# A change to a kernel

A Trainium2 kernel in Tile for eight cores. Each change is traced through the code before it is run; then its result is given, and at the end why.

## The inputs

From the reference program:

~~~python
kernel_name = 'mk_early_fusion_d1_tok_img512_r4_610bca'
~~~

The reference program's inputs, by name, type and shape, before any split over the cores:

~~~text
x: bfloat16 [64, 3, 96, 96]
txt: bfloat16 [64, 77, 128]
L0_tok_W_main: bfloat16 [64, 768]
L0_tok_b_main: bfloat16 [64]
L0_tok_W_sx: bfloat16 [16, 768]
L0_tok_b_sx: bfloat16 [16]
L0_tok_W_sy: bfloat16 [16, 768]
L0_tok_b_sy: bfloat16 [16]
L0_tok_ln_g: bfloat16 [128]
L0_tok_ln_b: bfloat16 [128]
L0_attn_Wq: bfloat16 [128, 512]
L0_attn_Wkv: bfloat16 [128, 1024]
L0_attn_Wo: bfloat16 [512, 128]
L0_attn_bo: bfloat16 [128]
L0_ffn_gate_w: bfloat16 [16, 128]
L0_ffn_expert_bias: bfloat16 [16]
L0_ffn_shared_gate_up: bfloat16 [256, 128]
L0_ffn_shared_down: bfloat16 [128, 128]
L0_ffn_expert_gate_up: bfloat16 [16, 256, 128]
L0_ffn_expert_down: bfloat16 [16, 128, 128]
~~~

## The kernel

This version passes the check below.

~~~python
from concourse import mybir
import concourse.bass as bass
ALU = mybir.AluOpType
ACT = mybir.ActivationFunctionType
BF = mybir.dt.bfloat16
HF = mybir.dt.float16
F32 = mybir.dt.float32
AX = mybir.AxisListType
CORES = ("core_a", "core_b", "hbm")
S = 113
NI = 36
NT = 77
H4 = 4 * S
EPS = 1e-5
def input_shard_spec():
    return {"x": (CORES, None, None, None), "txt": (CORES, None, None)}
def kernel(tc, ins, outs):
    nc = tc.nc
    V, A, P, T = nc.vector, nc.scalar, nc.gpsimd, nc.tensor
    out = outs[0]
    ET = mybir.EngineType
    with tc.sbuf_pool(name="cst", bufs=1) as cst, tc.sbuf_pool(name="wk", bufs=2) as wk, \
            tc.psum_pool(name="ps", bufs=1) as ps, \
            tc.manual_schedule(engines={ET.PE, ET.Activation, ET.DVE, ET.Pool}):
        mm = lambda shape, dt, name: ps.tile(shape, dt, name=name, tag="mm", bufs=2)
        pair = lambda tag, name, rows=128: ps.tile([rows, 2, 512], F32, name=name, tag=tag)
        idf = cst.tile([128, 128], F32, name="idf")
        P.memset(idf[:], 0.0)
        P.affine_select(out=idf[:], in_=idf[:], compare_op=ALU.not_equal, fill=1.0, base=0,
                        pattern=[[-1, 128]], channel_multiplier=1)
        xs = cst.tile([96, 3, 8, 96], BF, name="xs")
        xsrc = ins["x"].rearrange("b c (h p) w -> c h b (p w)", p=8)
        xeng = [nc.sync, nc.scalar, nc.sync]
        txs = cst.tile([NT, 8, 128], BF, name="txs")
        wst = cst.tile([128, 48, 16], BF, name="wst")
        om = cst.tile([128, 128], BF, name="om")
        V.memset(om[:], 1.0 / 128)
        wsr = cst.tile([128, 48, 16], BF, name="wsr")
        mk1 = cst.tile([128, 1], F32, name="mk1")
        mk2 = cst.tile([128, 1], F32, name="mk2")
        for c in range(3):
            dst = xs[:, c].rearrange("q p w -> q (p w)")
            xeng[c].dma_start(out=dst, in_=xsrc[c])
        nc.scalar.dma_start(out=txs[:], in_=ins["txt"].rearrange("b s d -> (b s) d").rearrange("(p j) d -> p j d", j=8))
        A.preload_act_table_set("natural_log_exp_and_others")
        wsx = ins["L0_tok_W_sx"].rearrange("o (c x) -> o c x", x=16)
        wsy = ins["L0_tok_W_sy"].rearrange("o (c x) -> o c x", x=16)
        nc.sync.dma_start(out=wst[0:64], in_=ins["L0_tok_W_main"].rearrange("o (c x) -> o c x", x=16))
        P.dma_start(out=wst[96:128], in_=wsy.unsqueeze(0).to_broadcast([2, 16, 48, 16]))
        P.dma_start(out=wsr[64:96], in_=wsx.unsqueeze(0).to_broadcast([2, 16, 48, 16]))
        P.memset(mk1[:], 1.0)
        P.memset(mk2[:], 1.0)
        P.affine_select(out=mk1[:], in_=mk1[:], compare_op=ALU.is_ge, fill=0.0, base=79, pattern=[[0, 1]], channel_multiplier=-1)
        P.affine_select(out=mk2[:], in_=mk2[:], compare_op=ALU.is_ge, fill=0.0, base=-80, pattern=[[0, 1]], channel_multiplier=1)
        wq = cst.tile([128, 512], BF, name="wq")
        wkv = cst.tile([128, 1024], BF, name="wkv")
        wo = cst.tile([128, 4, 128], BF, name="wo")
        nc.sync.dma_start(out=wkv[:], in_=ins["L0_attn_Wkv"][:, :])
        nc.sync.dma_start(out=wq[:], in_=ins["L0_attn_Wq"][:, :])
        vecb = cst.tile([128, 4], BF, name="vecb")
        col = lambda n: ins[n].rearrange("(o u) -> o u", u=1)
        P.dma_start(out=vecb[0:64, 0:1], in_=col("L0_tok_b_main"))
        P.dma_start(out=vecb[64:96, 0:1], in_=col("L0_tok_b_sx").unsqueeze(0).to_broadcast([2, 16, 1]))
        P.dma_start(out=vecb[96:128, 0:1], in_=col("L0_tok_b_sy").unsqueeze(0).to_broadcast([2, 16, 1]))
        P.dma_start(out=vecb[:, 1:2], in_=col("L0_tok_ln_g"))
        P.dma_start(out=vecb[:, 2:3], in_=col("L0_tok_ln_b"))
        P.dma_start(out=vecb[:, 3:4], in_=col("L0_attn_bo"))
        nc.sync.dma_start(out=wo[:], in_=ins["L0_attn_Wo"].rearrange("(c p) d -> p c d", p=128))
        ebias = cst.tile([S, 16], BF, name="ebias")
        nc.sync.dma_start(out=ebias[:], in_=ins["L0_ffn_expert_bias"].rearrange("(u e) -> u e", u=1).to_broadcast([S, 16]))
        gwT = cst.tile([128, 1, 16], BF, name="gwT")
        guT = cst.tile([128, 1, 17 * 256], BF, name="guT")
        dnT = cst.tile([128, 1, 17 * 128], BF, name="dnT")
        nc.sync.dma_start_transpose(out=gwT[:], in_=ins["L0_ffn_gate_w"][:, :])
        nc.sync.dma_start_transpose(out=guT[:, :, 4096:4352], in_=ins["L0_ffn_shared_gate_up"][:, :])
        nc.sync.dma_start_transpose(out=dnT[:, :, 2048:2176], in_=ins["L0_ffn_shared_down"][:, :])
        nc.sync.dma_start_transpose(out=guT[:, :, 0:4096], in_=ins["L0_ffn_expert_gate_up"].rearrange("e f d -> (e f) d"))
        nc.sync.dma_start_transpose(out=dnT[:, :, 0:2048], in_=ins["L0_ffn_expert_down"].rearrange("e f d -> (e f) d"))
        selfW = cst.tile([128, 3, 2, 128], BF, name="selfW")
        nX = cst.tile([128, 3, 2, 64], BF, name="nX")
        nY = cst.tile([128, 3, 64], BF, name="nY")
        idb = cst.tile([128, 128], BF, name="idb")
        cm = cst.tile([128, 128], BF, name="cm")
        epsc = cst.tile([128, 1], F32, name="epsc")
        V.memset(epsc[:], EPS)
        V.memset(selfW[:, :, :, 96:128], 0.0)
        V.memset(nX[:, :, :, 16:48], 0.0)
        V.memset(nY[:, :, 16:48], 0.0)
        V.tensor_copy(idb[:], idf[:])
        V.tensor_scalar(cm[:], idf[:], -1.0 / 128, None, ALU.add)
        hT = cst.tile([128, 8, S], HF, name="hT")
        hnT = cst.tile([128, 8, S], HF, name="hnT")
        h2T = cst.tile([128, 8, S], HF, name="h2T")
        xnT = cst.tile([128, 8, S], HF, name="xnT")
        qT = cst.tile([128, 4, 8, S], HF, name="qT")
        kT = cst.tile([128, 4, 8, S], HF, name="kT")
        oT = cst.tile([128, 4, 8, S], BF, name="oT")
        XT = cst.tile([128, 3, 2, 288], BF, name="XT")
        vsb = cst.tile([S, 8, 8, 65], HF, name="vsb")
        idh = cst.tile([128, 128], HF, name="idh")
        sel = cst.tile([128, 4, S], BF, name="sel")
        sel4 = cst.tile([128, 4], BF, name="sel4")
        nmz = [cst.tile([S, 2, 64], BF, name="nmz%d" % i) for i in range(2)]
        vec = cst.tile([128, 4], F32, name="vec")
        gcm = cst.tile([128, 128], HF, name="gcm")
        wrm = pair("o", "wrm")
        def warm(n):
            for _ in range(n):
                T.matmul(wrm[:, 0, 0:128], om[:], om[:], start=True, stop=True)
        warm(24)
        xps = []
        for c in range(3):
            xr = wk.tile([96, 6, 8, 16], BF, name="xr", tag="xr", bufs=3)
            V.tensor_copy(xr[:].rearrange("p w y x -> p y w x"), xs[:, c].rearrange("p y (w x) -> p y w x", x=16))
            xp = ps.tile([128, 6, 12, 8], BF, name="xp", tag=("s1", "s2", "mm")[c], bufs=2 if c == 2 else 1)
            for w in range(6):
                T.transpose(xp[:, w].rearrange("p a b -> p (a b)"), xr[:, w].rearrange("p y x -> p (y x)"), idb[0:96, 0:96])
            dst = XT[:, c].rearrange("p s (b h w) -> p s w h b", w=6, h=6)
            src = xp[:].rearrange("p w (h s) b -> p s w h b", s=2)
            xps.append((dst, src))
            warm(2)
        tp = mm([128, 8, 78], BF, "tp")
        for b in range(8):
            T.transpose(tp[:, b, 0:NT], txs[:, b, :], idb[0:NT, 0:NT])
        for c in range(2):
            A.activation(xps[c][0][:, 1], xps[c][1][:, 1], ACT.Copy)
            V.tensor_copy(xps[c][0][:, 0], xps[c][1][:, 0])
        txT = cst.tile([128, 616], HF, name="txT")
        V.tensor_copy(txT[:].rearrange("p (r j) -> p j r", j=8), tp[:, :, 0:NT])
        V.tensor_scalar(wst[64:96, :, 8:16], wsr[64:96, :, 0:8], mk1[64:96], None, ALU.mult)
        V.tensor_scalar(wst[64:96, :, 0:8], wsr[64:96, :, 8:16], mk2[64:96], None, ALU.mult)
        A.activation(xps[2][0][:, 1], xps[2][1][:, 1], ACT.Copy)
        V.tensor_copy(xps[2][0][:, 0], xps[2][1][:, 0])
        wt = mm([128, 3, 2, 128], BF, "wt")
        warm(2)
        for k in range(6):
            T.transpose(wt[:, k // 2, k % 2, :], wst[:, k * 8:(k + 1) * 8, :].rearrange("p a b -> p (a b)"), idb[:])
        A.activation(selfW[:, :, :, 0:96], wt[:, :, :, 0:96], ACT.Copy)
        V.tensor_copy(selfW[:, :, 1, 96:112], wt[:, :, 0, 96:112])
        V.tensor_copy(selfW[:, :, 0, 112:128], wt[:, :, 1, 112:128])
        V.tensor_copy(nX[:, :, :, 0:16], wt[:, :, :, 80:96])
        V.tensor_copy(nX[:, :, :, 48:64], wt[:, :, :, 64:80])
        V.tensor_copy(nY[:, :, 0:16], wt[:, :, 1, 96:112])
        V.tensor_copy(nY[:, :, 48:64], wt[:, :, 0, 112:128])
        P.tensor_copy(vec[:], vecb[:])
        P.tensor_scalar(gcm[:], cm[:], vec[:, 1:2], None, ALU.mult)
        P.memset(vsb[:, :, :, 64:65], 1.0)
        P.tensor_tensor(sel4[:], idf[:, 0:4], idf[:, 64:68], ALU.add)
        P.tensor_copy(sel[:], sel4[:].unsqueeze(2).to_broadcast([128, 4, S]))
        for i in range(2):
            P.memset(nmz[i][:], 0.0)
        P.tensor_copy(idh[:], idf[:])
        sel16 = cst.tile([16, 4, 128], BF, name="sel16")
        P.tensor_copy(sel16[:], idf[0:16, 0:4].unsqueeze(2).to_broadcast([16, 4, 128]))
        P.tensor_copy(hT[:, :, NI:S], txT[:].rearrange("p (b s) -> p b s", b=8))
        cent = pair("s1", "cent")
        for hf in range(2):
            T.matmul(cent[:, hf, 0:308], cm[:], txT[:, hf * 308:hf * 308 + 308], start=True, stop=True)
        sqt = wk.tile([128, 2, 308], BF, name="sqt", bufs=1)
        A.activation(sqt[:], cent[:, :, 0:308], ACT.Square)
        tok = mm([128, 512], F32, "tok")
        k = 0
        for c in range(3):
            for s in range(2):
                T.matmul(tok[:, 0:288], selfW[:, c, s, :], XT[:, c, s, :], start=(k == 0), stop=False, skip_group_check=True)
                k += 1
        vart = pair("s2", "vart")
        for hf in range(2):
            T.matmul(vart[:, hf, 0:308], om[:], sqt[:, hf, :], start=True, stop=True)
        rst = wk.tile([128, 2, 308], F32, name="rst", bufs=1)
        A.activation(rst[:], vart[:, :, 0:308], ACT.Ln, bias=epsc[:])
        A.activation(rst[:], rst[:], ACT.Exp, scale=-0.5)
        tx = tok[:, 0:288].rearrange("p (r w) -> p r w", w=6)
        ty = tok[:, 0:288].rearrange("p (b r) -> p b r", b=8)
        for c in range(3):
            xx = XT[:, c].rearrange("p s (r w) -> p s r w", w=6)
            xy = XT[:, c].rearrange("p s (b r) -> p s b r", b=8)
            T.matmul(tx[64:96, :, 0:5], nX[:, c, 0, 0:32], xx[:, 0, :, 1:6], start=False, stop=False, skip_group_check=True)
            T.matmul(ty[96:128, :, 0:30], nY[:, c, 0:32], xy[:, 0, :, 6:36], start=False, stop=False, skip_group_check=True)
            T.matmul(tx[64:96, :, 1:6], nX[:, c, 0, 32:64], xx[:, 0, :, 0:5], start=False, stop=False, skip_group_check=True)
            T.matmul(ty[96:128, :, 6:36], nY[:, c, 32:64], xy[:, 1, :, 0:30], start=False, stop=False, skip_group_check=True)
            T.matmul(tx[64:96, :, 0:5], nX[:, c, 1, 0:32], xx[:, 1, :, 1:6], start=False, stop=False, skip_group_check=True)
            T.matmul(tx[64:96, :, 1:6], nX[:, c, 1, 32:64], xx[:, 1, :, 0:5], start=False, stop=(c == 2), skip_group_check=True)
        tokb = wk.tile([128, 288], HF, name="tokb", bufs=1)
        A.activation(tokb[:], tok[:, 0:288], ACT.Identity, bias=vec[:, 0:1])
        V.tensor_tensor(hnT[:, :, NI:S].rearrange("p (a b) s -> p a b s", a=2),
                        cent[:, :, 0:308].rearrange("p a (b s) -> p a b s", b=4),
                        rst[:].rearrange("p a (b s) -> p a b s", b=4), ALU.mult)
        tags = ("o", "s1", "s2")
        qk_n = [0]
        def qk_txt(c, isq):
            w, dstT = (wq, qT) if isq else (wkv, kT)
            pp = pair(tags[qk_n[0] % 3], "qk")
            qk_n[0] += 1
            for hf in range(2):
                T.matmul(pp[:, hf, 0:308], w[:, c * 128:(c + 1) * 128], hnT[:, hf * 4:hf * 4 + 4, NI:S], start=True, stop=True)
            return (dstT[:, c, :, NI:S].rearrange("p (a b) s -> p a b s", a=2), pp[:, :, 0:308].rearrange("p a (b s) -> p a b s", b=4), isq)
        def qk_img(c2, isq):
            w, dstT = (wq, qT) if isq else (wkv, kT)
            pp = pair(tags[qk_n[0] % 3], "qk")
            qk_n[0] += 1
            for k in range(2):
                c = c2 * 2 + k
                T.matmul(pp[:, k, 0:288], w[:, c * 128:(c + 1) * 128], hnT[:, :, 0:NI], start=True, stop=True)
            return (dstT[:, c2 * 2:c2 * 2 + 2, :, 0:NI], pp[:, :, 0:288].rearrange("p a (b s) -> p a b s", b=8), isq)
        def ev(o, i, isq, act):
            if act:
                A.activation(o, i, ACT.Copy, scale=0.125 if isq else 1.0)
            elif isq:
                V.tensor_scalar(o, i, 0.125, None, ALU.mult)
            else:
                V.tensor_copy(o, i)
        cen1 = mm([128, 512], F32, "cen1")
        T.matmul(cen1[:, 0:288], cm[:], tokb[:], start=True, stop=True)
        sq1 = wk.tile([128, 288], BF, name="sq1", bufs=1)
        A.activation(sq1[:], cen1[:, 0:288], ACT.Square)
        ev(*qk_txt(0, True), False)
        var1 = mm([128, 512], F32, "var1")
        T.matmul(var1[:, 0:288], om[:], sq1[:], start=True, stop=True)
        rs1 = wk.tile([128, 288], F32, name="rs1", bufs=1)
        A.activation(rs1[:], var1[:, 0:288], ACT.Ln, bias=epsc[:])
        A.activation(rs1[:], rs1[:], ACT.Exp, scale=-0.5)
        ev(*qk_txt(0, False), False)
        t1 = wk.tile([128, 288], HF, name="t1", bufs=1)
        q1 = qk_txt(1, True)
        V.tensor_tensor(t1[:], cen1[:, 0:288], rs1[:], ALU.mult)
        ev(*q1, True)
        P.tensor_scalar(hT[:, :, 0:NI], t1[:].rearrange("p (b r) -> p b r", b=8), vec[:, 1:2], vec[:, 2:3], ALU.mult, ALU.add)
        cbp = mm([128, 4], F32, "cbp")
        T.matmul(cbp[:, 0:1], cm[:], vecb[:, 2:3], start=True, stop=True)
        cbv = cst.tile([128, 1], F32, name="cbv")
        V.tensor_copy(cbv[:], cbp[:, 0:1])
        cen2 = mm([128, 512], F32, "cen2")
        T.matmul(cen2[:, 0:288], gcm[:], t1[:], start=True, stop=True)
        sq2 = wk.tile([128, 288], BF, name="sq2", bufs=1)
        A.activation(sq2[:], cen2[:, 0:288], ACT.Square, bias=cbv[:])
        ev(*qk_txt(1, False), False)
        var2 = mm([128, 512], F32, "var2")
        T.matmul(var2[:, 0:288], om[:], sq2[:], start=True, stop=True)
        rs2 = wk.tile([128, 288], F32, name="rs2", bufs=1)
        A.activation(rs2[:], var2[:, 0:288], ACT.Ln, bias=epsc[:])
        A.activation(rs2[:], rs2[:], ACT.Exp, scale=-0.5)
        ev(*qk_txt(2, True), False)
        q2 = qk_txt(2, False)
        V.scalar_tensor_tensor(hnT[:, :, 0:NI], cen2[:, 0:288].rearrange("p (b r) -> p b r", b=8), cbv[:],
                               rs2[:].rearrange("p (b r) -> p b r", b=8), ALU.add, ALU.mult)
        ev(*q2, True)
        ev(*qk_txt(3, True), True)
        ev(*qk_txt(3, False), False)
        for c2 in range(2):
            ev(*qk_img(c2, True), True)
            ev(*qk_img(c2, False), False)
        gdr = [nc.dram_tensor("gdr%d" % i, [16, H4], BF) for i in range(2)]
        Gb = [cst.tile([128, 16, H4], BF, name="Gb%d" % i) for i in range(2)]
        st = {}
        def do_v(b):
            vp = mm([S, 512], F32, "vp")
            T.matmul(vp[:], hnT[:, b, :], wkv[:, 512:1024], start=True, stop=True)
            A.activation(vsb[:, b, :, 0:64], vp[:].rearrange("p (h d) -> p h d", h=8), ACT.Copy)
        def do_s1(b):
            s1 = pair("s1", "s1", S)
            for c in range(4):
                for p in range(2):
                    r = slice(p * 64, p * 64 + 64)
                    T.matmul(s1[:, p, c * S:(c + 1) * S], qT[r, c, b, :], kT[r, c, b, :], start=True, stop=True)
            V.tensor_reduce(nmz[b % 2][:, :, 0:4], s1[:, :, 0:H4].rearrange("p a (c k) -> p a c k", c=4), AX.X, ALU.max, negate=True)
        def do_s2(b):
            s2 = pair("s2", "s2", S)
            for c in range(4):
                for p in range(2):
                    r = slice(p * 64, p * 64 + 64)
                    T.matmul(s2[:, p, c * S:(c + 1) * S], kT[r, c, b, :], qT[r, c, b, :], start=(c == 0), stop=False, skip_group_check=True)
            for c in range(4):
                for p in range(2):
                    r = slice(p * 64, p * 64 + 64)
                    T.matmul(s2[:, p, c * S:(c + 1) * S], sel[r, c, :], st["nms", b][r, :], start=False, stop=(c == 3), skip_group_check=True)
            pt = wk.tile([S, 2, H4], HF, name="pt", tag="pt", bufs=3)
            A.activation(pt[:], s2[:, :, 0:H4], ACT.Exp)
            st["pt", b] = pt
        def do_pv(b):
            o = pair("o", "o", S)
            pt = st["pt", b]
            for c in range(4):
                for p in range(2):
                    T.matmul(o[:, p, c * 65:(c + 1) * 65], pt[:, p, c * S:(c + 1) * S], vsb[:, b, 2 * c + p, :], start=True, stop=True)
            ov = o[:, :, 0:260].rearrange("p a (c d) -> p a c d", c=4)
            rc = wk.tile([S, 2, 4], F32, name="rc", tag="rc")
            V.reciprocal(rc[:], ov[:, :, :, 64])
            on = wk.tile([S, 4, 2, 64], BF, name="on", tag="on")
            V.tensor_tensor(on[:].rearrange("q c p d -> q p c d"), ov[:, :, :, 0:64],
                            rc[:].unsqueeze(3).to_broadcast([S, 2, 4, 64]), ALU.mult)
            st["on", b] = on
        def do_tr(t):
            tr = mm([128, 5, 114], BF, "tr")
            if 0 <= t - 3 < 8:
                for c in range(4):
                    T.transpose(tr[:, c, 0:S], st["on", t - 3][:, c].rearrange("p a d -> p (a d)"), idb[0:S, 0:S])
            if t < 8:
                T.transpose(tr[:, 4, 0:S], nmz[t % 2][:].rearrange("q a z -> q (a z)"), idb[0:S, 0:S])
                nms = wk.tile([128, S], BF, name="nms", tag="nms")
                V.tensor_copy(nms[:], tr[:, 4, 0:S])
                st["nms", t] = nms
            if 0 <= t - 3 < 8:
                A.activation(oT[:, :, t - 3, :], tr[:, 0:4, 0:S], ACT.Copy)
        alloc = lambda tag, name: ps.tile([128, 512], F32, name=name, tag=tag, bufs=2 if tag == "mm" else 1)
        class Group:
            def __init__(self, b0, nb):
                self.bs, self.n, self.nb = slice(b0, b0 + nb), nb * S, nb
                self.id = b0
            def flat(self, t):
                return t[:, self.bs, :].rearrange("p b s -> p (b s)")
            def wo(self, tag):
                self.ap = alloc(tag, "ap_")
                for c in range(4):
                    T.matmul(self.ap[:, 0:self.n], wo[:, c, :], oT[:, c, self.bs, :].rearrange("p b s -> p (b s)"), start=(c == 0), stop=(c == 3))
            def h2(self):
                V.scalar_tensor_tensor(self.flat(h2T), self.ap[:, 0:self.n], vec[:, 3:4], self.flat(hT), ALU.add, ALU.add)
            def cen(self, tag):
                self.ce = alloc(tag, "cen")
                T.matmul(self.ce[:, 0:self.n], cm[:], self.flat(h2T), start=True, stop=True)
            def sq(self):
                self.s = wk.tile([128, self.n], BF, name="sq", tag="sq%d" % self.id, bufs=1)
                A.activation(self.s[:], self.ce[:, 0:self.n], ACT.Square)
            def var(self, tag):
                self.va = alloc(tag, "var")
                T.matmul(self.va[:, 0:self.n], om[:], self.s[:], start=True, stop=True)
            def rs(self):
                self.r = wk.tile([128, self.n], F32, name="rs", tag="rs%d" % self.id, bufs=1)
                A.activation(self.r[:], self.va[:, 0:self.n], ACT.Ln, bias=epsc[:])
                A.activation(self.r[:], self.r[:], ACT.Exp, scale=-0.5)
            def xn(self):
                V.tensor_tensor(self.flat(xnT), self.ce[:, 0:self.n], self.r[:], ALU.mult)
        class Route:
            def __init__(self, hf):
                self.hf = hf
            def logits(self, tag):
                self.lg = alloc(tag, "lg")
                self.lv = self.lg[0:S, 0:64].rearrange("p (j e) -> p j e", j=4)
                for j in range(4):
                    T.matmul(self.lv[:, j, :], xnT[:, self.hf * 4 + j, :], gwT[:, 0, :], start=True, stop=True)
            def sig(self):
                self.af = wk.tile([S, 4, 16], F32, name="af")
                A.activation(self.af[:], self.lv, ACT.Exp, scale=-1.0)
                A.activation(self.af[:], self.af[:], ACT.Ln, bias=1.0)
                A.activation(self.af[:], self.af[:], ACT.Exp, scale=-1.0)
            def pick(self):
                af = self.af
                rsc = wk.tile([S, 4, 16], F32, name="rsc")
                V.tensor_tensor(rsc[:], af[:], ebias[:].unsqueeze(1).to_broadcast([S, 4, 16]), ALU.add)
                m8 = wk.tile([S, 4, 8], F32, name="m8")
                for j in range(4):
                    V.max(m8[:, j, :], rsc[:, j, :])
                gt = wk.tile([S, 4, 16], F32, name="gt")
                V.tensor_tensor(gt[:], rsc[:], m8[:, :, 2:3].to_broadcast([S, 4, 16]), ALU.is_ge)
                self.gt = gt
            def weigh(self):
                gt = self.gt
                V.tensor_tensor(gt[:], gt[:], self.af[:], ALU.mult)
                gs = wk.tile([S, 4], F32, name="gs")
                V.tensor_reduce(gs[:], gt[:], AX.X, ALU.add)
                V.tensor_scalar(gs[:], gs[:], 1e-9, None, ALU.add)
                gr = wk.tile([S, 4], F32, name="gr")
                V.reciprocal(gr[:], gs[:])
                self.gb = wk.tile([S, 4, 16], BF, name="gb")
                V.tensor_tensor(self.gb[:], gt[:], gr[:].unsqueeze(2).to_broadcast([S, 4, 16]), ALU.mult)
            def spread(self):
                gtp = mm([16, 4, 114], BF, "gtp")
                for j in range(4):
                    T.transpose(gtp[:, j, 0:S], self.gb[:, j, :], idb[0:S, 0:S])
                gts = wk.tile([16, H4], BF, name="gts")
                V.tensor_copy(gts[:].rearrange("p (j s) -> p j s", j=4), gtp[:, :, 0:S])
                self.gts = gts
                nc.sync.dma_start(out=gdr[self.hf][:, :], in_=gts[:])
                for q4 in range(0 if self.hf else 1, 4):
                    nc.sync.dma_start(out=Gb[self.hf][:, q4 * 4:q4 * 4 + 4, :],
                                      in_=gdr[self.hf][q4 * 4:q4 * 4 + 4, :].unsqueeze(0).to_broadcast([128, 4, H4]))
        def do_ot(b):
            tr = mm([128, 4, 114], BF, "tr")
            for c in range(4):
                T.transpose(tr[:, c, 0:S], st["on", b][:, c].rearrange("p a d -> p (a d)"), idb[0:S, 0:S])
            A.activation(oT[:, :, b, :], tr[:, 0:4, 0:S], ACT.Copy)
        gA, g1, g2 = Group(0, 4), Group(4, 3), Group(7, 1)
        rA, rB = Route(0), Route(1)
        do_s1(0)
        do_v(0)
        do_v(1)
        for t in range(8):
            if 0 <= t - 2 < 8:
                do_pv(t - 2)
            if t + 2 < 8:
                do_v(t + 2)
            do_tr(t)
            if t + 1 < 8:
                do_s1(t + 1)
            do_s2(t)
            if t == 6:
                gA.wo("mm")
        gA.h2()
        gA.cen("s1")
        do_pv(6)
        gA.sq()
        do_ot(5)
        gA.var("mm")
        gA.rs()
        do_pv(7)
        do_ot(6)
        gA.xn()
        do_ot(7)
        g1.wo("s2")
        g2.wo("o")
        rA.logits("s1")
        rA.sig()
        g1.h2()
        g1.cen("s2")
        g2.h2()
        g2.cen("o")
        g1.sq()
        rA.pick()
        g1.var("s1")
        g2.sq()
        g1.rs()
        g2.var("mm")
        g2.rs()
        rA.weigh()
        rA.spread()
        g1.xn()
        g2.xn()
        rB.logits("mm")
        rB.sig()
        every = [cst.tile([S, 8, 512], BF, name="every%d" % i) for i in range(2)]
        mine = [cst.tile([S, 512], BF, name="mine%d" % i) for i in range(2)]
        cyc = ("s1", "s2", "o")
        flat = lambda t, hf: t[:, hf * 4:hf * 4 + 4, :].rearrange("p b s -> p (b s)")
        steps = [[(0, 16), (1, 16)]] + [[(hf, e), (hf, e + 1)] for hf in range(2) for e in range(0, 16, 2)]
        accs = []
        xgs, hms = {}, {}
        npair = [0]
        def nextpair(name):
            npair[0] += 1
            return pair(cyc[npair[0] % 3], name)
        def make_xg(n):
            if n >= len(steps):
                return
            hf, e = steps[n][0]
            eng, tag, bufs = (V, "xgv", 3) if n in (1, 2, 5, 9, 12) else (P, "xgp", 8)
            if n in (1, 2):
                gp = nextpair("gp")
                for k in range(2):
                    T.matmul(gp[:, k, 0:H4], sel16[:, e + k, :], rA.gts[:], start=True, stop=True)
                xgs[n] = wk.tile([128, 2, H4], HF, name="xg", tag="xgv", bufs=3)
                V.tensor_tensor(xgs[n][:], flat(xnT, hf).unsqueeze(1).to_broadcast([128, 2, H4]), gp[:, :, 0:H4], ALU.mult)
                return
            xgs[n] = wk.tile([128, 2, H4], HF, name="xg", tag=tag, bufs=bufs)
            eng.tensor_tensor(xgs[n][:], flat(xnT, hf).unsqueeze(1).to_broadcast([128, 2, H4]), Gb[hf][:, e:e + 2, :], ALU.mult)
        def gate_up(n):
            g = nextpair("g")
            for k, (hf, e) in enumerate(steps[n]):
                T.matmul(g[:, k, 0:H4], guT[:, 0, e * 256:e * 256 + 128], flat(xnT, hf), start=True, stop=True)
            sg = wk.tile([128, 2, H4], BF, name="sg", tag="sg", bufs=3)
            A.activation(sg[:], g[:, :, 0:H4], ACT.Silu)
            u = nextpair("u")
            for k, (hf, e) in enumerate(steps[n]):
                T.matmul(u[:, k, 0:H4], guT[:, 0, e * 256 + 128:e * 256 + 256], flat(xnT, hf) if e == 16 else xgs[n][:, k, :], start=True, stop=True)
            hms[n] = wk.tile([128, 2, H4], BF, name="hm", tag="hm", bufs=3)
            V.tensor_tensor(hms[n][:], u[:, :, 0:H4], sg[:], ALU.mult)
        def down(n):
            for k, (hf, e) in enumerate(steps[n]):
                if e == 16:
                    accs.append(alloc("mm", "acc"))
                T.matmul(accs[hf][:, 0:H4], dnT[:, 0, e * 128:(e + 1) * 128], hms[n][:, k, :], start=(e == 16), stop=(e == 15), skip_group_check=True)
        ys = {}
        def finish_y(hf):
            ys[hf] = wk.tile([128, H4], BF, name="y")
            V.tensor_tensor(ys[hf][:], accs[hf][:, 0:H4], flat(h2T, hf), ALU.add)
        def finish(hf, tag):
            y = ys[hf]
            yt = ps.tile([S, 4, 128], BF, name="yt", tag=tag, bufs=2 if tag == "mm" else 1)
            for j in range(4):
                T.transpose(yt[:, j, :], y[:].rearrange("p (t j) -> p j t", j=4)[:, j, :], idb[:])
            A.activation(mine[hf][:], yt[:].rearrange("p j d -> p (j d)"), ACT.Copy)
        last = len(steps) - 1
        for n in range(len(steps)):
            gate_up(n)
            if n == 0:
                rB.pick()
                rB.weigh()
                make_xg(1)
            if n == 1:
                rB.spread()
            make_xg(n + 2)
            if n >= 1:
                down(n - 1)
            if n == 9:
                finish_y(0)
            if n == 11:
                finish(0, "mm")
        down(last)
        finish_y(1)
        finish(1, "s1")
        with tc.collective(replica_groups=[list(range(8))], shared_outs=[every[0][:], every[1][:]], sems=2) as cc:
            incs = []
            for hf in range(2):
                incs.append(cc.remote_dma_broadcast_einops(every[hf][:], mine[hf][:], remote_sem=cc.sems[hf], repeat="R p f -> S p R f"))
            for hf in range(2):
                cc.wait_inc(cc.sems[hf], incs[hf], acquire=[every[hf][:]])
        for hf in range(2):
            nc.sync.dma_start(out=out.rearrange("(r g b) s d -> g r (b s) d", g=2, b=4)[hf].rearrange("r (p j) d -> p r (j d)", j=4),
                              in_=every[hf][:])
~~~

## The check

Each version is built for the chip and then run in the instruction-level simulator with its race detector on. The run must end, and the outputs must be finite and agree with the reference within bounds. A version can fail by a data race, a semaphore race, a deadlock, NaN or inf, wrong values, a read of memory that it has not written, or a refusal by the build. The simulator fills memory that was never written with NaN and refuses most reads of bytes that still belong to an earlier tile. Tile gives a tile its slot at its first write; tiles of one tag take their slots in the order in which the code first writes them, while other ready work may be reordered; a deadlock over slots is found when the kernel is built.

## Change 1, to the kernel above

~~~diff
--- before.py
+++ after.py
@@ -119,20 +119,20 @@
             src = xp[:].rearrange("p w (h s) b -> p s w h b", s=2)
             xps.append((dst, src))
             warm(2)
+        V.tensor_scalar(wst[64:96, :, 8:16], wsr[64:96, :, 0:8], mk1[64:96], None, ALU.mult)
+        V.tensor_scalar(wst[64:96, :, 0:8], wsr[64:96, :, 8:16], mk2[64:96], None, ALU.mult)
         tp = mm([128, 8, 78], BF, "tp")
         for b in range(8):
             T.transpose(tp[:, b, 0:NT], txs[:, b, :], idb[0:NT, 0:NT])
         for c in range(2):
             A.activation(xps[c][0][:, 1], xps[c][1][:, 1], ACT.Copy)
             V.tensor_copy(xps[c][0][:, 0], xps[c][1][:, 0])
+        A.activation(xps[2][0][:, 1], xps[2][1][:, 1], ACT.Copy)
+        V.tensor_copy(xps[2][0][:, 0], xps[2][1][:, 0])
         txT = cst.tile([128, 616], HF, name="txT")
         V.tensor_copy(txT[:].rearrange("p (r j) -> p j r", j=8), tp[:, :, 0:NT])
-        V.tensor_scalar(wst[64:96, :, 8:16], wsr[64:96, :, 0:8], mk1[64:96], None, ALU.mult)
-        V.tensor_scalar(wst[64:96, :, 0:8], wsr[64:96, :, 8:16], mk2[64:96], None, ALU.mult)
-        A.activation(xps[2][0][:, 1], xps[2][1][:, 1], ACT.Copy)
-        V.tensor_copy(xps[2][0][:, 0], xps[2][1][:, 0])
         wt = mm([128, 3, 2, 128], BF, "wt")
-        warm(2)
+        warm(6)
         for k in range(6):
             T.transpose(wt[:, k // 2, k % 2, :], wst[:, k * 8:(k + 1) * 8, :].rearrange("p a b -> p (a b)"), idb[:])
         A.activation(selfW[:, :, :, 0:96], wt[:, :, :, 0:96], ACT.Copy)
@@ -153,6 +153,7 @@
         sel16 = cst.tile([16, 4, 128], BF, name="sel16")
         P.tensor_copy(sel16[:], idf[0:16, 0:4].unsqueeze(2).to_broadcast([16, 4, 128]))
         P.tensor_copy(hT[:, :, NI:S], txT[:].rearrange("p (b s) -> p b s", b=8))
+        warm(10)
         cent = pair("s1", "cent")
         for hf in range(2):
             T.matmul(cent[:, hf, 0:308], cm[:], txT[:, hf * 308:hf * 308 + 308], start=True, stop=True)
@@ -195,14 +196,16 @@
             for hf in range(2):
                 T.matmul(pp[:, hf, 0:308], w[:, c * 128:(c + 1) * 128], hnT[:, hf * 4:hf * 4 + 4, NI:S], start=True, stop=True)
             return (dstT[:, c, :, NI:S].rearrange("p (a b) s -> p a b s", a=2), pp[:, :, 0:308].rearrange("p a (b s) -> p a b s", b=4), isq)
-        def qk_img(c2, isq):
+        def qk_img(g, isq):
             w, dstT = (wq, qT) if isq else (wkv, kT)
             pp = pair(tags[qk_n[0] % 3], "qk")
             qk_n[0] += 1
-            for k in range(2):
-                c = c2 * 2 + k
-                T.matmul(pp[:, k, 0:288], w[:, c * 128:(c + 1) * 128], hnT[:, :, 0:NI], start=True, stop=True)
-            return (dstT[:, c2 * 2:c2 * 2 + 2, :, 0:NI], pp[:, :, 0:288].rearrange("p a (b s) -> p a b s", b=8), isq)
+            for c in range(4):
+                T.matmul(pp[:, c // 2, (c % 2) * 144:(c % 2) * 144 + 144], w[:, c * 128:(c + 1) * 128], hnT[:, g * 4:g * 4 + 4, 0:NI],
+                         start=True, stop=True)
+            o = dstT[:].rearrange("p (a c) b s -> p a c b s", a=2)[:, :, :, g * 4:g * 4 + 4, 0:NI]
+            i = pp[:, :, 0:288].rearrange("p a (c b s) -> p a c b s", c=2, b=4)
+            return o, i, isq
         def ev(o, i, isq, act):
             if act:
                 A.activation(o, i, ACT.Copy, scale=0.125 if isq else 1.0)
@@ -247,9 +250,9 @@
         ev(*q2, True)
         ev(*qk_txt(3, True), True)
         ev(*qk_txt(3, False), False)
-        for c2 in range(2):
-            ev(*qk_img(c2, True), True)
-            ev(*qk_img(c2, False), False)
+        for g in range(2):
+            ev(*qk_img(g, True), True)
+            ev(*qk_img(g, False), False)
         gdr = [nc.dram_tensor("gdr%d" % i, [16, H4], BF) for i in range(2)]
         Gb = [cst.tile([128, 16, H4], BF, name="Gb%d" % i) for i in range(2)]
         st = {}
@@ -277,8 +280,8 @@
             pt = wk.tile([S, 2, H4], HF, name="pt", tag="pt", bufs=3)
             A.activation(pt[:], s2[:, :, 0:H4], ACT.Exp)
             st["pt", b] = pt
-        def do_pv(b):
-            o = pair("o", "o", S)
+        def do_pv(b, tag="o"):
+            o = pair(tag, "o", S)
             pt = st["pt", b]
             for c in range(4):
                 for p in range(2):
@@ -324,9 +327,10 @@
             def var(self, tag):
                 self.va = alloc(tag, "var")
                 T.matmul(self.va[:, 0:self.n], om[:], self.s[:], start=True, stop=True)
-            def rs(self):
+            def ln(self):
                 self.r = wk.tile([128, self.n], F32, name="rs", tag="rs%d" % self.id, bufs=1)
                 A.activation(self.r[:], self.va[:, 0:self.n], ACT.Ln, bias=epsc[:])
+            def ex(self):
                 A.activation(self.r[:], self.r[:], ACT.Exp, scale=-0.5)
             def xn(self):
                 V.tensor_tensor(self.flat(xnT), self.ce[:, 0:self.n], self.r[:], ALU.mult)
@@ -374,10 +378,11 @@
                 for q4 in range(0 if self.hf else 1, 4):
                     nc.sync.dma_start(out=Gb[self.hf][:, q4 * 4:q4 * 4 + 4, :],
                                       in_=gdr[self.hf][q4 * 4:q4 * 4 + 4, :].unsqueeze(0).to_broadcast([128, 4, H4]))
-        def do_ot(b):
+        def do_ot(b, early=lambda: None):
             tr = mm([128, 4, 114], BF, "tr")
             for c in range(4):
                 T.transpose(tr[:, c, 0:S], st["on", b][:, c].rearrange("p a d -> p (a d)"), idb[0:S, 0:S])
+            early()
             A.activation(oT[:, :, b, :], tr[:, 0:4, 0:S], ACT.Copy)
         gA, g1, g2 = Group(0, 4), Group(4, 3), Group(7, 1)
         rA, rB = Route(0), Route(1)
@@ -396,35 +401,36 @@
             if t == 6:
                 gA.wo("mm")
         gA.h2()
-        gA.cen("s1")
         do_pv(6)
+        gA.cen("mm")
         gA.sq()
         do_ot(5)
-        gA.var("mm")
-        gA.rs()
-        do_pv(7)
-        do_ot(6)
+        do_pv(7, "s1")
+        gA.var("s2")
+        do_ot(6, early=gA.ln)
+        do_ot(7, early=gA.ex)
         gA.xn()
-        do_ot(7)
-        g1.wo("s2")
-        g2.wo("o")
-        rA.logits("s1")
+        g1.wo("s1")
+        rA.logits("o")
+        g2.wo("s2")
         rA.sig()
         g1.h2()
-        g1.cen("s2")
+        g1.cen("s1")
         g2.h2()
-        g2.cen("o")
+        g2.cen("s2")
         g1.sq()
+        g2.sq()
         rA.pick()
-        g1.var("s1")
-        g2.sq()
-        g1.rs()
+        g1.var("o")
+        g1.ln()
+        g1.ex()
         g2.var("mm")
-        g2.rs()
+        g2.ln()
+        g2.ex()
         rA.weigh()
-        rA.spread()
         g1.xn()
         g2.xn()
+        rA.spread()
         rB.logits("mm")
         rB.sig()
         every = [cst.tile([S, 8, 512], BF, name="every%d" % i) for i in range(2)]
@@ -482,12 +488,14 @@
         for n in range(len(steps)):
             gate_up(n)
             if n == 0:
+                make_xg(1)
+            make_xg(n + 2)
+            if n == 0:
                 rB.pick()
+            if n == 1:
                 rB.weigh()
-                make_xg(1)
-            if n == 1:
+            if n == 2:
                 rB.spread()
-            make_xg(n + 2)
             if n >= 1:
                 down(n - 1)
             if n == 9:
~~~

### Trace

1. Inventory, in diff order.
 - The two `wst[64:96]` mask multiplies move ahead of the `tp` transposes, and the third `xps` copy moves ahead of `txT`. `warm(2)` becomes `warm(6)`, and `warm(10)` is added before `cent` (bank pair `o`, tile `wrm`).
 - `qk_img` is regrouped by batch halves: four 144-column matmuls into a pair, with a five-dim evacuation view.
 - `do_pv` gains a tag, `rs` is split into `ln` and `ex`, and `do_ot` gains a hook `early`.
 - The tail after the attention loop is reordered, with new tags `mm`, `s1`, `s2`, `o` for `gA`, `g1`, `g2` and `rA`.
 - `rA.spread()` moves after `g1.xn`/`g2.xn`.
 - In the expert loop, `make_xg` runs first, `rB.pick` comes after it at n=0, `rB.weigh` moves to n=1, and `rB.spread` moves to n=2.

2. Prologue. Do the multiplies read `wsr[64:96]` before it exists? The DMA `P.dma_start(out=wsr[64:96], ...)` and the masks `mk1`, `mk2` are all written earlier in the text, so Tile orders them. Tag `mm` sees `xp` (c=2), `tp`, `wt`. `wt` needs one of the first two freed, and both readers of the c=2 `xp` as well as the `txT` copy stand above it. This closes.

3. `warm(10)`. Is `wrm` still the owner of tag `o`? The next tile of that tag is the first `qk` pair, from `qk_txt(0, True)`, with `tags[0] = "o"`. It is written after `warm(10)`, and the added writes go to a bank pair that no engine reads. They are TensorE instructions in program order, so the claim holds.

4. `qk_img`. For c=0..3 the destinations are bank 0 columns 0:144, bank 0 columns 144:288, then the same two ranges in bank 1. Does the second `start=True` in a bank destroy the first result? The Trainium skill's PSUM page says `first_mm` clears only the written bits of the bank, not its data, and neither group accumulates afterwards. The moving operand is 4 x 36 = 144 columns, matching the output.
 The view `o` is [128, 2, 2, 4, 36], with steps 1808, 904, 113, 1. Its a and c steps merge (1808 = 2 x 904). The input's c, b, s merge into a run of 288. Even unmerged there are four free dims, and the SBUF page speaks of a 4-D layout with partitions counted separately. Element (a, c, b, s) of both sides is chunk 2a+c, batch 4g+b, so the values agree and both trips g=0,1 cover the eight batches.

5. Attention tail, tag by tag. After t=7, `ap_` and the last `tr` hold the two `mm` slots.
 - `gA.h2()` frees `ap_`, so `gA.cen("mm")` fits.
 - `do_ot(5)` takes the other slot once the `oT` copy of batch 4 is done, a copy issued earlier on ScalarE.
 - `do_pv(7, "s1")` replaces `s1` of batch 7, already read by the `tensor_reduce`.
 - `gA.var("s2")` replaces `s2` of batch 7, already read by the Exp.
 - `do_ot(6)` and `do_ot(7)` reuse one `mm` slot in turn, each freed by the preceding `oT` copy. `gA.cen` keeps the other slot until `gA.xn()`.
 - Tile `on` has two slots: batch 7 needs batch 5 freed, and `do_ot(5)` stands before `do_pv(7)`.
 - The hooks put `ln` ahead of the batch 6 copy and `ex` ahead of the batch 7 copy. `ln` waits on `gA.var`, issued before those transposes. No cycle here.

6. Group and route tiles.
 - `g1.wo("s1")` follows the batch 7 `on` read. `rA.logits("o")` follows the batch 6 one. `g2.wo("s2")` follows `gA.ln`.
 - `g1.cen("s1")` and `g2.cen("s2")` each follow their own `h2`, which frees `ap_`.
 - `g1.var("o")` follows the first Exp of `rA.sig`.
 - `g2.var("mm")`, then `gtp` of `rA.spread`, then `rB.logits("mm")` need two slots at a time: `g2.ln` frees `va`, and the `gts` copy frees `gtp`.
 - The logits of `rB` read `xnT` after both `xn`. All of these releases sit earlier in program order.

7. Expert loop at n=0. `gate_up(0)` takes pairs `s2`, `o`. `make_xg(1)` takes `s1`, and `make_xg(2)` takes `s2` after the Silu. `rA.gts` was written by `rA.spread()`. `xgv` has three slots for steps 1, 2, 5, 9, 12. Then `rB.pick()` reads `af`. This part closes.

8. n=1. `gate_up(1)`, `make_xg(3)`, `rB.weigh()`, then `if n >= 1: down(n - 1)` runs `down(0)`. `steps[0]` is `[(0, 16), (1, 16)]`, so `accs.append(alloc("mm", "acc"))` runs twice and both accumulators are written there. `alloc` gives `bufs=2 if tag == "mm"`. Both `mm` slots now belong to `accs[0]` and `accs[1]`.

9. n=2. `gate_up(2)` and `make_xg(4)` run, then `rB.spread()`. Its first line is `gtp = mm([16, 4, 114], BF, "gtp")`, also tag `mm`, first written by `T.transpose(gtp[:, j, 0:S], ...)` on TensorE. Does any slot get free before that? `accs[0]` is read by `finish_y(0)` at n=9, and it is accumulated by `down(1)` to `down(8)` until `stop=(e == 15)`. `accs[1]` ends after `down(last)`. Both lie after the transposes in the text.

10. Could the transposes slip behind those matmuls? PE is among the engines of `tc.manual_schedule(engines={ET.PE, ...})`, and first writes of one tag keep code order. `gtp` therefore waits on the release of `accs[0]`, while that release waits on `down(1)` to `down(8)`, queued behind `gtp` on TensorE. Moreover `Gb[1]`, needed from step 9, comes only out of this `spread`. In the printed original, `rB.spread()` at n=1 stood before `down(0)`, so `gtp` was first written and freed before the accumulators. The cycle is closed.

11. Remaining. `finish(0, "mm")` at n=11 would follow the release of `accs[0]` and is unaffected on its own. The collective is untouched.

12. Weighing. Steps 2 to 7 hold. The move of `rB.spread` from n=1 to n=2 puts a third `mm` tile behind two long-lived accumulators in a two-slot tag, on every schedule. The forecast is a deadlock over slots, found at build before any value is computed.

Verdict before the run: it deadlocks (chance of passing: 3 in 100).

### Result

The version deadlocked.

~~~text
concourse.bass_interp.DeadlockException: Deadlock detected!
Tile gtp_1020 (needed by I-1021, InstMatmult from kernel.py::373) is waiting for a slot of tag 'mm' of pool 'ps' (bufs=2); all of that tag's slots are held by acc_1004, acc_1006.
If the tiles on a line above must be live at the same time, raise bufs= for their tag or give some of them another tag.
Core 0, ins I-1022, InstMatmult from kernel.py::373 deadlocked waiting for instruction I-1021, InstMatmult from kernel.py::373 to start in instruction I-1022
Core 0, ins I-1023, InstMatmult from kernel.py::373 deadlocked waiting for instruction I-1021, InstMatmult from kernel.py::373 to start in instruction I-1023
Core 0, ins I-1026, InstTensorCopy from kernel.py::375 deadlocked waiting for instruction I-1024, InstMatmult from kernel.py::373 to complete in instruction I-1026
Core 0, ins I-1026, InstTensorCopy from kernel.py::375 deadlocked waiting for instruction I-1021, InstMatmult from kernel.py::373 to complete in instruction I-1026
Core 0, ins I-1026, InstTensorCopy from kernel.py::375 deadlocked waiting for instruction I-1022, InstMatmult 
~~~

## Trying a fix

Steps 8 to 10 found it: `gtp_1020`, first written by I-1021, wants a slot of tag `mm` (bufs=2) held by `acc_1004` and `acc_1006`, the two accumulators of `down(0)`. `rB.spread()` has to stand before `down(0)`, hence at n=1, behind `rB.weigh()`.

~~~diff
--- before.py
+++ after.py
@@ -495,5 +495,4 @@
             if n == 1:
                 rB.weigh()
-            if n == 2:
                 rB.spread()
             if n >= 1:
~~~

At n=1 the two `mm` slots last held `gtp` of `rA` and `lg` of `rB`, both already read out. The new `gtp` takes one, and its `gts` copy frees it for an accumulator without needing any `down`. `gb` is ready from `rB.weigh()` just above, and `Gb[1]` is first read by `make_xg(9)` at n=7. The remaining risk is a fault in the reordered tail or in `qk_img` that the build stop hid; the tag counts there close. Chance of passing: 91 in 100.

The patched version passed the check.

The run confirms that the cycle is gone and that no second fault stood behind it in the simulator; the patched version was not run on a chip. The patch cures the fault and gives up only the one-trip delay of `rB.spread()`, while `rB.weigh()` stays at n=1. The try's "has to stand before `down(0)`" holds only while `gtp` shares the two-slot tag `mm` with the two accumulators; a tag with a releasable slot would also serve.

## Why change 1 failed

A tile can take a slot only if the work that releases that slot does not itself wait behind the tile's first write. It was broken here through `bufs=2` on tag `mm`, which the two accumulators filled, and through TensorE's fixed order under `tc.manual_schedule`. Before the change, `rB.spread()` stood ahead of `down(0)`, so the `gts` copy freed `gtp` for an accumulator.

On a chip. The build stops while the instructions are being ordered, so no program exists and nothing reaches a chip.

The trace in hindsight. The forecast was right. Steps 8 to 10 decided it, and those steps hold. The patched version keeps the rest of the change, so the regrouped `qk_img`, the `early` hooks and the retagged tail of steps 4 to 6 passed together with it in the simulator; no run tested any of them alone. Step 10's side remark that `Gb[1]` depends on the same `spread` also agrees with the code, since steps from 9 on read it.

To carry over. When a block that allocates a tile is moved, list which tiles of its tag are live at its new place, long-lived accumulators above all, and check that some slot is released by work, on any engine, that does not itself wait behind the new tile's first write.
